# A change to a kernel

A Trainium2 kernel in raw Bass. Each change is traced through the code before it is run; then its result is given, and at the end why.

## The inputs

From the reference program:

~~~python
kernel_name = 'mk_macaron_d1_jaxref_r4_378d84'
~~~

The reference program's inputs, by name, type and shape:

~~~text
L0_attn_x: float32 [4, 1024, 256]
L0_attn_log_dt: float32 [256]
L0_attn_log_A_real: float32 [256, 32]
L0_attn_A_imag: float32 [256, 32]
L0_attn_C_real: float32 [256, 32]
L0_attn_C_imag: float32 [256, 32]
L0_attn_W: float32 [256, 256]
L0_attn_b: float32 [256]
L0_ffn_w1_w: float32 [1024, 256]
L0_ffn_w1_s: float32 [1024]
L0_ffn_w2_w: float32 [1024, 256]
L0_ffn_w2_s: float32 [1024]
L0_ffn_h1_w: float32 [1024, 1024]
L0_ffn_h1_s: float32 [1024]
L0_ffn_h2_w: float32 [1024, 1024]
L0_ffn_h2_s: float32 [1024]
L0_ffn_w3_w: float32 [256, 1024]
L0_ffn_w3_s: float32 [256]
~~~

## The kernel

This version passes the check below. Parts that the changes do not touch are left out, as marked.

~~~python
from contextlib import ExitStack
import concourse.bass as bass
import numpy as np
from concourse import mybir
ALU = mybir.AluOpType
ACT = mybir.ActivationFunctionType
F32 = mybir.dt.float32
F32R = mybir.dt.float32r
I32 = mybir.dt.int32
AX_X = mybir.AxisListType.X
P = 128
B, L, D, N2, HID = 4, 1024, 256, 32, 1024
TOK = L // 2
TILES = 2 * B
ALL = 2 * TILES
J = TOK // P
KD = D // P
KH = HID // P
# ... lines 19 to 25 left out
SEEDS = 10
EXPS = SEEDS // 2
NV, NU = 8, 4
PIECE = 16
PIECES = P // PIECE
SPAN = NU * NV
CHUNK = 2048
LINE = 512
WEIGHTS = (2 * KD + 2 * KH) * HID + KH * D
N_CHUNKS = WEIGHTS // CHUNK
AHEAD = 5
FIRST = {0: slice(0, 128), 1: slice(128, 256), 2: slice(256, 512), 4: slice(512, 1024)}
WARM_UP = (512, 512, 256)
SEVEN_FROM = 13
HALF = TOK // 2
NEAR, FAR = slice(0, HALF), slice(HALF, TOK)
FRONT_CHUNKS = 2
LEAD = 64
# ... lines 44 to 54 left out
def shape_constants():
# ... lines 56 to 70 left out
    half = i // 64
    quarter = np.pi * (2 * i + 1) / 1024
    eighth = [np.pi * (2 * n + 1) / 2048 for n in (i, 255 - i)]
    cols = [c, s, -ci, cd[:, None], sd[:, None],
            np.stack([2.0 * is_re, -2.0 * (1 - is_re), half == 0, half == 1, is_re, 1 - is_re, -is_re], 1),
# ... lines 76 to 78 left out
def at_u(T, k):
    return T * PER_U + k + 1
# ... lines 81 to 84 left out
def seven(T):
    return T >= SEVEN_FROM
def at_pair(T, q):
    return (T - SEVEN_FROM) * 4 + q + 1
def at_block_pair(T, g):
    return (T - SEVEN_FROM) * 2 + g + 1
# ... lines 91 to 99 left out
    if T in (1, 2):
        return 13, 14
    if T in (3, 4):
# ... lines 103 to 109 left out
    if T in (1, 2):
# ... lines 111 to 122 left out
def norm_calls():
    calls = [("early", 0), ("late", 0)]
    for T in range(ALL):
# ... lines 126 to 130 left out
    return {c: n for n, c in enumerate(calls)}
NORMS = norm_calls()
def build(nc, a, out):
    ctx = ExitStack()
    with ctx:
        def sem(name):
            return ctx.enter_context(nc.semaphore(name))
        def scratch(name, shape):
            return nc.dram_tensor(name, shape, F32, kind="Internal").ap()
        x1_d, x2_d = scratch("x1_d", (TILES * TOK, D)), scratch("x2_d", (TILES * TOK, D))
        z2_d = scratch("z2_d", (TILES * TOK, D))
# ... lines 142 to 148 left out
        def zone(start, *tensors):
            made = []
            for name, shape, *dt in tensors:
                made.append(nc.alloc_sbuf_tensor_at(name, shape, dt[0] if dt else F32, offset=base + start))
                start += (size(shape) + 31) // 32 * 32
            assert start <= arena_bytes - 32, (start, arena_bytes)
            return (*made, start)
        scales, small, single, LAST = zone(0, ("scales", [P, 4, KH]), ("small", [P, N_SMALL]), ("single", [P, 4]))
        LAST += (LINE - 64 - base - LAST) % LINE
        w3, FRONT = zone(LAST, ("w3", [P, KH, D], F32R))
        raw_3, _ = zone(LAST, ("raw_3", [P, KH * D]))
        FRONT += 64
        assert (base + FRONT) % LINE == 0
        w1, w2, h1, h2, W0 = zone(FRONT, ("w1", [P, KD, HID], F32R), ("w2", [P, KD, HID], F32R),
                                  ("h1", [P, KH, HID], F32R), ("h2", [P, KH, HID], F32R))
        front, _ = zone(FRONT - LEAD, ("front", [P, 2, 4, 2, HALF], F32R))
        front_f, _ = zone(FRONT - LEAD, ("front_f", [P, 2, 4, 2, HALF]))
        raws, _ = zone(FRONT, ("raws", [P, WEIGHTS - KH * D]))
        assert _ == W0
        s3, ident, flip, X0 = zone(W0, ("s3", [P, D]), ("ident", [P, P]), ("flip", [P, P]))
        assert (base + X0) % LINE == 0
        count, warm, ones, top = (single[:, i:i + 1] for i in range(4))
        hid_a_hi, hid_a_lo, hid_b_hi, hid_b_lo, xin, act_o, gz, Z0 = zone(
            X0, ("hid_a_hi", [P, KH, TOK], F32R), ("hid_a_lo", [P, KH, TOK], F32R),
            ("hid_b_hi", [P, KH, TOK], F32R), ("hid_b_lo", [P, KH, TOK], F32R),
            ("xin", [P, J, D]), ("act_o", [P, ACT_SLOTS, TOK]), ("gz", [P, J, D]))
        HB = X0 + 2 * 4 * KH * TOK
        fifth, _ = zone(X0 + 4 * KH * TOK, ("fifth", [P, KH, TOK]))
        fifth = fifth[:, KH - 2:, FAR]
        T4, T2 = range(2)
        B22, B21, T1, T3 = range(4)
        zf, low, _ = zone(HB, ("zf", [P, KD, TOK]), ("low", [P, CHUNK], I32))
        assert _ <= HB + 4 * KH * TOK
        gated = gz[:, :, :].rearrange("p j d -> p (j d)").rearrange("p (m n) -> p m n", m=2)
        wtop, pair = hid_b_lo[:, KH - 1, 2:3], hid_b_lo[:, KH - 1, 0:2]
        zhi, zlo = hid_b_hi[:, 0:KD], hid_b_lo[:, 0:KD]
        zb, wb, fb, tt, ks, tables, stats, mv, vare, rstd, flags, expo, _ = zone(
            Z0, ("zb", [P, 8, D]), ("wb", [P, 8, D]), ("fb", [P, 8, D]), ("tt", [P, 4, D]),
            ("ks", [P, 2, 4, D]), ("tables", [P, 6, P]), ("stats", [P, J, 6]), ("mv", [P, J, 2]), ("vare", [P, J]),
# ... lines 188 to 203 stand in the diff
        par, _ = zone(TAB0, ("par", [P, 5, P]))
        tmp, ea, ek, er, et, _ = zone(
            Z0, ("tmp", [P, 21, P]), ("ea", [P, SEEDS, P]), ("ek", [P, EXPS, P]), ("er", [P, EXPS, P]),
            ("et", [P, EXPS, P]))
        vre, vim, ure, uim, ZS = zone(
            Z0, ("vre", [P, 2, P, NV]), ("vim", [P, 2, P, NV]), ("ure", [P, 2, P, NU]), ("uim", [P, 2, P, NU]))
        assert _ <= ZS
        sn, cs, x12, _ = zone(ZS, ("sn", [P, SEEDS, P]), ("cs", [P, SEEDS, P]), ("x12", [P, 2, P]))
        assert _ <= TAB0
        xt, et1, et2, _ = zone(ZS, ("xt", [P, 2, P, NU]), ("et1", [P, P, NU]), ("et2", [P, P, NU]))
        gm, tab, gr, pt, _ = zone(ZS, ("gm", [P, PIECE, 2, SPAN]), ("tab", [P, 2, PIECE, SPAN]),
                                  ("gr", [P, PIECE, SPAN]), ("pt", [P, PIECE, SPAN]))
        assert _ <= TAB0
        ct, _ = zone(TAB0, ("ct", [P, 2, P, 3]))
        kt = zb[:, :, :].rearrange("p u d -> p (u d)").rearrange("p (g a r j) -> p a g r j", g=4, j=2, a=A8)
        ps = ctx.enter_context(nc.psum_tensor("ps", [P, 8, 512], F32))
        s_w = {c: sem(f"s_w{c}") for c in range(2, N_CHUNKS)}
        s_first = [sem(f"s_first{n}") for n in range(len(FIRST))]
        s_x0, s_blank, s_zj, s_ztj, s_zfj = (sem(n) for n in ("s_x0", "s_blank", "s_zj", "s_ztj", "s_zfj"))
        s_ident, s_const, s_par, s_taps, s_tab = (sem(n) for n in ("s_ident", "s_const", "s_par", "s_taps", "s_tab"))
        s_placed, s_raw_d, s_raw, s_scales, s_ahead = (sem(n) for n in (
            "s_placed", "s_raw_d", "s_raw", "s_scales", "s_ahead"))
        s_one, s_low, s_wmax, s_wsum, s_flag, s_s3 = (sem(n) for n in (
            "s_one", "s_low", "s_wmax", "s_wsum", "s_flag", "s_s3"))
        s_step, s_arg, s_fun, s_seed, s_copied, s_units, s_tabled, s_turned, s_factor, s_masked = (sem(n) for n in (
            "s_step", "s_arg", "s_fun", "s_seed", "s_copied", "s_units", "s_tabled", "s_turned", "s_factor", "s_masked"))
        s_tap, s_kev, s_kd, s_kt = (sem(n) for n in ("s_tap", "s_kev", "s_kd", "s_kt"))
        s_xg, s_xr, s_xst, s_z2st = (sem(n) for n in ("s_xg", "s_xr", "s_xst", "s_z2st"))
        s_bn, s_mv, s_stat, s_rstd, s_z, s_z2 = (sem(n) for n in ("s_bn", "s_mv", "s_stat", "s_rstd", "s_z", "s_z2"))
        s_half = sem("s_half")
        s_pair = sem("s_pair")
        s_zt, s_zhi, s_zlo, s_u, s_act, s_gate, s_ghi, s_glo, s_hi, s_split, s_o, s_upd, s_x = (sem(n) for n in (
            "s_zt", "s_zhi", "s_zlo", "s_u", "s_act", "s_gate", "s_ghi", "s_glo", "s_hi", "s_split", "s_o", "s_upd",
            "s_x"))
        s_zb, s_dv, s_r4, s_rb, s_ef, s_cpe, s_xe, s_ei, s_sce, s_uvp = (sem(n) for n in (
            "s_zb", "s_dv", "s_r4", "s_rb", "s_ef", "s_cpe", "s_xe", "s_ei", "s_sce", "s_uvp"))
        s_of, s_cpo, s_ab, s_oi, s_sco, s_inv, s_yt, s_tr, s_g, s_pj, s_x2, s_x2st = (sem(n) for n in (
            "s_of", "s_cpo", "s_ab", "s_oi", "s_sco", "s_inv", "s_yt", "s_tr", "s_g", "s_pj", "s_x2", "s_x2st"))
        s_prod, s_pre, s_preo, s_wt, s_xc, s_bias = (sem(n) for n in (
            "s_prod", "s_pre", "s_preo", "s_wt", "s_xc", "s_bias"))
# ... lines 244 to 250 stand in the diff
            "s_p1", "s_p1c", "s_p5", "s_p5c", "s_p6", "s_sum1", "s_sum2", "s_chi"))
        s_ksl = [sem("s_ksl0"), sem("s_ksl1")]
        s_kst = [sem("s_kst0"), sem("s_kst1")]
        block = ctx.enter_context(nc.Block())
        def turned(i):
            return ks[:, i % 2] if i < 6 else tt[:, :, :] if i == 6 else fb[:, 0:4]
        def bank(i, n=1):
            return ps[:, i:i + n, :].rearrange("p a b -> p (a b)")
        def units(i):
            return ps[:, i, :].rearrange("p (u d) -> p u d", u=2)
        def rows(dram, tile):
            return dram[tile * TOK:(tile + 1) * TOK, :].rearrange("(j p) d -> p j d", p=P)
        def chunk(c):
            return slice(c * CHUNK, (c + 1) * CHUNK)
        def raw(c):
            return raws[:, chunk(c)] if c < N_CHUNKS - 1 else raw_3[:, :]
        A11, A12 = h2[:, 0::2, 0:TOK].bitcast(F32), h2[:, 1::2, 0:TOK].bitcast(F32)
        A21, A22 = h2[:, 0::2, TOK:].bitcast(F32), h2[:, 1::2, TOK:].bitcast(F32)
        def alone(q, part):
            return (alone_hi, alone_lo)[q // 2][:, q % 2, part]
        def sum_row(n, q):
            row = (0, 4, 8)[n] + q
            return (sums_hi, sums_lo)[row // 6][:, row % 6]
        def flat_of(t):
            return t[:, :, :].rearrange("p k n -> p (k n)")
        def place(c):
            at = c * CHUNK
            for t in (w1, w2, h1, h2, w3):
                flat = flat_of(t)
                n = flat.shape[1]
                if at < n:
                    return flat[:, at:at + CHUNK]
# ... lines 283 to 293 stand in the diff
                for c in range(first, last):
                    sp.dma_start(raw(c), a["weights"][:, chunk(c)]).then_inc(s_w[c], 16)
            by_columns = lambda t: t[:, 0:2 * CHUNK].rearrange("p (k n) -> p k n", n=HID)
            sp.dma_start(gz[:, 0:2], rows(a["x"], 0)[:, 0:2]).then_inc(s_x0, 16)
            sp.dma_start(gz[:, 2:4], rows(a["x"], 0)[:, 2:4]).then_inc(s_xg, 16)
            sp.dma_start(ident[:, :], a["ident"]).then_inc(s_ident, 16)
            for n, cols in enumerate(FIRST.values()):
                if n == 3:
                    sp.dma_start(scales[:, :, :], a["scales"]).then_inc(s_scales, 16)
                sp.dma_start(by_columns(raws)[:, :, cols], by_columns(a["weights"])[:, :, cols]).then_inc(s_first[n], 16)
            sp.dma_start(s3[:, :], a["w3_s"]).then_inc(s_const, 16)
            sp.dma_start(small[:, :], a["small"]).then_inc(s_const, 16)
            load_weights(2, N_CHUNKS)
            sp.dma_start(par[:, :, :], a["s4d"]).then_inc(s_par, 16)
            sp.dma_start(xin[:, :, :], rows(a["x"], 0)).then_inc(s_xr, 16)
            sp.dma_start(flip[:, :], a["flip"]).then_inc(s_taps, 16)
            sp.wait_ge(s_flag, 1)
            with sp.If(sp.value_load(flag[0:1, 0:1], min_val=0, max_val=0xFFF * P) != 0):
# ... lines 312 to 326 left out
            def load_next(T):
                if T + 1 < ALL:
                    if T + 1 >= TILES and T % 2 == 1:
                        sp.wait_ge(s_x2st, 32 * ((T + 1 - TILES) // 2 + 1))
# ... lines 331 to 344 left out
            def load_taps(c, i):
# ... lines 346 to 349 left out
                else:
                    sp.wait_ge(s_prod, n - 1)
                sp.dma_start(ks[:, i % 2], k_d[:, i]).then_inc(s_ksl[i % 2], 16)
            def load_batch(c):
                if c == 1:
                    sp.wait_ge(s_turn, 8)
                else:
                    sp.wait_ge(s_tr, c - 1)
# ... lines 358 to 360 left out
            def store_batch(c):
                sp.wait_ge(s_x2, c)
                for g in range(2):
                    sp.dma_start(rows(x2_d, 2 * (c - 1) + g), wb[:, g * J:(g + 1) * J]).then_inc(s_x2st, 16)
# ... lines 365 to 372 left out
            for T in range(ALL):
# ... lines 374 to 393 left out
                elif second:
# ... lines 395 to 406 left out
                    if second < B:
# ... lines 408 to 410 left out
                if T == SEVEN_FROM - 2:
# ... lines 412 to 420 left out
        def _(pool):
# ... lines 422 to 425 left out
            def inverse_root(which, tile, blocks=slice(0, J)):
# ... lines 427 to 434 left out
            inverse_root("early", 0, slice(0, 2))
            inverse_root("late", 0, slice(2, J))
# ... lines 437 to 444 left out
            for T in range(5, ALL):
                first, second = first_of(T), second_of(T)
                if second:
# ... lines 448 to 450 left out
                    for g in range(2):
                        half = wb[:, g * J:(g + 1) * J]
                        last = G.tensor_tensor(half, half, bias.unsqueeze(1).to_broadcast([P, J, D]), ALU.add)
# ... lines 454 to 463 left out
        def _(act):
            A = nc.scalar.activation
            def hidden(T, k, func, scale):
                if k < KH:
                    act.wait_ge(s_half, at_gate(T, k))
                else:
                    act.wait_ge(s_u, at_u(T, k))
                if k < ACT_SLOTS:
                    if T:
                        act.wait_ge(s_split, at_split(T - 1, k + PER_U - ACT_SLOTS))
                elif k - ACT_SLOTS < KH:
                    act.wait_ge(s_gate, at_gate(T, k - ACT_SLOTS))
                else:
                    act.wait_ge(s_split, at_split(T, k - ACT_SLOTS))
                source = 2 * (k % 2) if k < KH else bank_of(T, k)
                A(act_o[:, k % ACT_SLOTS], bank(source), func, scale=scale).then_inc(s_act, 1)
            def load_table(func):
                A(warm[:, :], scales[:, 0, 0:1], func)
# ... lines 482 to 496 stand in the diff
                act.dma_start(home.bitcast(F32), staged).then_inc(s_sum_ld[n], 16)
            def operands_high(T, k):
                q, slot = (k - KH) // 2, act_o[:, k % ACT_SLOTS]
                act.wait_ge(s_act, at_u(T, k))
                if k % 2 == 0:
                    A(alone(q, 0), slot[:, FAR], ACT.Copy).then_inc(s_hi_a, 1)
                else:
                    staging_read(act, T, q)
                    A(back[:, q, B22:B21 + 1, 0], slot.rearrange("p (h t) -> p h t", h=2), ACT.Copy).then_inc(s_hi_b, 1)
                    act.wait_ge(s_split, at_split(T, k - 1))
                    A(back[:, q, T1:T3 + 1, 0], back_f[:, q, T1:T3 + 1, 1], ACT.Copy).then_inc(s_hi_t, 1)
                    act.wait_ge(s_t4, at_pair(T, q))
                    A(front[:, :, q, 0], front_f[:, :, q, 1], ACT.Copy).then_inc(s_hi_u, 1)
            def copy_first_product(T, g):
                act.wait_ge(s_p1, at_block_pair(T, g))
                act.wait_ge(s_act, at_u(T, 2 * KH + 4 * g - 1))
# ... lines 513 to 516 left out
            def quadrant(T, k):
# ... lines 518 to 522 left out
                act.wait_ge(s_u, at_u(T, k))
# ... lines 524 to 527 left out
                for i in range(2):
                    last = A(slot[:, i], bank(c)[:, i * HALF:(i + 1) * HALF], ACT.Gelu,
                             scale=scales[:, 3, first + i:first + i + 1])
                last.then_inc(s_act, 1)
                act.wait_ge(s_act, at_u(T, k))
# ... lines 533 to 608 left out
            def gelus(c):
                act.wait_ge(s_tr, c)
                for k in range(KD):
                    for half in range(2):
                        last = A(ga[:, k, half * TOK:(half + 1) * TOK], bank(4 + 2 * k + half), ACT.Gelu)
# ... lines 614 to 620 left out
            def spectral(T, k):
                first, second = first_of(T), second_of(T)
                if T == 3 and k == 21:
                    act.wait_ge(s_tap, PIECES)
                    sums = ps[:, 4:8, :].rearrange("p n c -> p (n c)").rearrange("p (f a b) -> p b a f", a=A8, b=4)
                    homes = wb[:, :, :].rearrange("p u d -> p (u d)").rearrange("p (b a f) -> p b a f", b=4, a=A8)
                    for b in range(4):
                        last = A(homes[:, b], sums[:, b], ACT.Copy)
                    last.then_inc(s_kev, 1)
                if T == 4:
# ... lines 631 to 634 left out
                    for i, after in enumerate((16, 16, 18, 19)):
# ... lines 636 to 642 left out
                    scale_odd(second)
                if second and k == 21:
                    gelus(second)
            def round_weights(c):
                act.wait_ge(s_low, max(c, 1))
                A(place(c), raw(c), ACT.Copy).then_inc(s_placed, 1)
            act.wait_ge(s_one, 1)
            A(warm[:, :], ones[:, :], ACT.Silu)
            z_first()
            act.wait_ge(s_scales, 16)
            for T in range(ALL):
                for m in range(KH):
                    hidden(T, m, ACT.Silu, scales[:, 0, m:m + 1])
                    if m:
                        gated_high(T, m - 1)
# ... lines 658 to 665 stand in the diff
                        round_weights(c)
                if T == 1:
                    sines()
                load_table(ACT.Gelu)
                if T == 0:
                    act.wait_ge(s_arg, 1)
                    A(et[:, 0:2], er[:, 0:2], ACT.Tanh, scale=0.5).then_inc(s_fun, 1)
                for k in range(KH, PER_U):
                    if k >= 2 * KH and seven(T):
                        quadrant(T, k)
                    else:
# ... lines 677 to 687 stand in the diff
                if first_of(T):
                    copy_odd(first_of(T))
        @block.vector
        def _(dve):
            V = nc.vector
            steps = [0]
            def step(ins):
                ins.then_inc(s_step, 1)
                steps[0] += 1
                dve.wait_ge(s_step, steps[0])
            dv = [0]
            def mark(ins):
                ins.then_inc(s_dv, 1)
                dv[0] += 1
            def marked():
# ... lines 703 to 705 left out
            def exp_reduce(x, n, part):
                k_, r_, h = ek[:, 0:n], er[:, 0:n], et[:, 0:n]
                if part == 0:
                    step(V.tensor_scalar(k_, x, LOG2E, 127.0, ALU.mult, ALU.add))
                    step(V.tensor_scalar(k_, k_, 254.0, 0.0, ALU.min, ALU.max))
                if part == 1:
# ... lines 712 to 714 left out
                if part == 2:
                    step(V.tensor_scalar(k_, k_, MAGIC + 127.0, None, ALU.add))
                    return V.tensor_scalar(k_.bitcast(I32), k_.bitcast(I32), 23, None, ALU.logical_shift_left)
# ... lines 718 to 732 left out
            def product(out_, x, y, temp, part):
                (x0, x1), (y0, y1) = x, (y if part == 0 else y[::-1])
                V.tensor_tensor(out_[part], x0, y0, ALU.mult)
                step(V.tensor_tensor(temp, x1, y1, ALU.mult))
                return V.tensor_tensor(out_[part], out_[part], temp, ALU.add if part else ALU.subtract)
            def third_power(re, im):
                return re[:, :, :, 3], im[:, :, :, 3]
            def first_exponents():
                dve.wait_ge(s_par, 16)
                for part in range(3):
                    last = exp_reduce(par[:, 0:2], 2, part)
# ... lines 744 to 748 left out
            def prepare(T, k):
# ... lines 750 to 814 left out
                if T == 1 and k == 19:
                    dve.wait_ge(s_seed, 1)
                    for part in range(2):
                        step(product(third_power(vre, vim), power(0), power(1), ct[:, :, :, 0], part))
                if (T, k) in ((1, 21), (2, 8)):
                    part = 2 - T
# ... lines 821 to 850 left out
            def powers_product(out_, n, x, y, i):
                q = slice(n * PIECE, (n + 1) * PIECE)
# ... lines 853 to 930 left out
            def fold_batch(c):
                dve.wait_ge(s_zb, 32 * c)
                if c > 1:
                    dve.wait_ge(s_x2st, 32 * (c - 1))
                V.tensor_tensor(wb[:, 0:4], zb[:, 0:4], zb[:, 4:8], ALU.add)
                mark(V.tensor_tensor(wb[:, 4:8], zb[:, 0:4], zb[:, 4:8], ALU.subtract))
            def fold_again():
                marked()
                pairs = wb[:, :, :].rearrange("p (t h j) d -> p t h (j d)", t=2, h=2)
                half = lambda i: zb[:, 4 * i:4 * i + 4].rearrange("p (t j) d -> p t (j d)", t=2)
                V.tensor_tensor(half(0), pairs[:, :, 0], pairs[:, :, 1], ALU.add)
                mark(V.tensor_tensor(half(1), pairs[:, :, 0], pairs[:, :, 1], ALU.subtract))
# ... lines 943 to 1012 left out
            def products(c, i):
# ... lines 1014 to 1020 left out
                V.tensor_tensor(tt.rearrange("p (h u) d -> p h (u d)", h=2), x, k_, ALU.mult).then_inc(s_prod, 1)
                dve.wait_ge(s_prod, n + 1)
# ... lines 1023 to 1048 left out
            def gather_odd_again():
                marked()
                both = lambda t: t.rearrange("p (g u) d -> p g (u d)", u=2)
                x = both(wb[:, :, :])
                o = both(fb[:, :, :])
# ... lines 1054 to 1078 left out
            def update(c):
                dve.wait_ge(s_bias, c)
                dve.wait_ge(s_pj, c)
                for g in range(2):
                    half = wb[:, g * J:(g + 1) * J]
                    last = V.tensor_tensor(half, half, bank(4 + 2 * g, 2).rearrange("p (j d) -> p j d", j=J), ALU.add)
# ... lines 1085 to 1160 left out
            def check_first():
                words = raws[:, 0:2 * CHUNK].rearrange("p (t k n) -> p t k n", t=2, k=KD).bitcast(I32)
                into = low[:, :].rearrange("p (k n) -> p k n", k=KD)
                for n, cols in enumerate(FIRST.values()):
                    dve.wait_ge(s_first[n], 16)
                    last = V.tensor_tensor(into[:, :, cols], words[:, 0, :, cols], words[:, 1, :, cols], ALU.bitwise_or)
                last.then_inc(s_low, 1)
            def check_weights(c):
                dve.wait_ge(s_w[c], 16)
                dve.wait_ge(s_low, c - 1)
                V.tensor_tensor(low[:, :], low[:, :], raw(c).bitcast(I32), ALU.bitwise_or).then_inc(s_low, 1)
            def weigh_bits():
                done = N_CHUNKS - 1
                for n in (CHUNK // 2, CHUNK // 4):
                    dve.wait_ge(s_low, done)
                    V.tensor_tensor(low[:, 0:n], low[:, 0:n], low[:, n:2 * n], ALU.bitwise_or).then_inc(s_low, 1)
                    done += 1
                part = low[:, 0:CHUNK // 4]
                dve.wait_ge(s_low, done)
                V.tensor_scalar(part, part, 0xFFF, None, ALU.bitwise_and).then_inc(s_low, 1)
                dve.wait_ge(s_low, done + 1)
                V.tensor_reduce(wtop, part, AX_X, ALU.max).then_inc(s_wmax, 1)
            def gate(T, m):
                dve.wait_ge(s_act, at_u(T, m))
                dve.wait_ge(s_u, at_u(T, m))
# ... lines 1186 to 1195 left out
            def split(T, k):
                hi, lo = (hid_b_hi, hid_b_lo) if k < 2 * KH else (hid_a_hi, hid_a_lo)
                source = act_o[:, k % ACT_SLOTS]
                dve.wait_ge(s_act, at_u(T, k))
# ... lines 1200 to 1202 left out
            def even_block(T, k):
                q, slot = (k - KH) // 2, act_o[:, k % ACT_SLOTS]
                dve.wait_ge(s_act, at_u(T, k))
# ... lines 1206 to 1210 left out
            def odd_block(T, k):
                q, n = (k - KH) // 2, at_pair(T, (k - KH) // 2)
                even, slot = act_o[:, (k - 1) % ACT_SLOTS], act_o[:, k % ACT_SLOTS]
                dve.wait_ge(s_act, at_u(T, k))
# ... lines 1215 to 1220 left out
                V.tensor_tensor(back[:, q, T1:T3 + 1, 1], back_f[:, q, T1:T3 + 1, 1],
                                back[:, q, T1:T3 + 1, 0].bitcast(F32), ALU.subtract).then_inc(s_lo_t, 1)
# ... lines 1223 to 1226 left out
                V.tensor_tensor(back[:, q, B22:B21 + 1, 1], slot.rearrange("p (h t) -> p h t", h=2),
                                back[:, q, B22:B21 + 1, 0].bitcast(F32), ALU.subtract).then_inc(s_split, 1)
            def both_of(i):
                return bank(i).rearrange("p (m t) -> p m t", m=2)
            def first_sum(T, g):
                dve.wait_ge(s_p6, at_block_pair(T, g))
                if g:
                    dve.wait_ge(s_act, at_u(T, 2 * KH + 2))
                dve.wait_ge(s_p5c, at_block_pair(T, g))
                V.tensor_tensor(both_of(2), both_of(3), fifth, ALU.add).then_inc(s_sum1, 1)
            def second_sum(T, g):
                dve.wait_ge(s_u, at_u(T, 2 * KH + 4 * g + 1))
                V.tensor_tensor(both_of(1), both_of(3), fifth, ALU.add).then_inc(s_sum2, 1)
            def quadrant_low(T, k):
                g, c = divmod(k - 2 * KH, 4)
                first, tokens = 2 * g + (0, 4, 0, 4)[c], (FAR, NEAR, NEAR, FAR)[c]
                dve.wait_ge(s_chi, (T - SEVEN_FROM) * KH + k - 2 * KH + 1)
# ... lines 1244 to 1291 stand in the diff
                V.tensor_tensor(zlo.rearrange("p k n -> p (k n)"), bank(0, 2),
                                zhi.rearrange("p k n -> p (k n)").bitcast(F32), ALU.subtract).then_inc(s_zlo, 1)
            V.memset(act_o[:, 0], 0.0).then_inc(s_blank, 1)
            dve.wait_ge(s_one, 1)
            V.tensor_copy(pair, ones[:, :].to_broadcast([P, 2])).then_inc(s_pair, 1)
            dve.wait_ge(s_x0, 16)
            norm_half("early", range(0, 2))
            dve.wait_ge(s_xg, 16)
            norm_half("late", range(2, J))
            finish_half("early", range(0, 2))
            finish_half("late", range(2, J))
            check_first()
            for T in range(ALL):
                if T == 0:
                    dve.wait_ge(s_ztj, J)
# ... lines 1307 to 1329 left out
                for k in range(KH, 2 * KH if seven(T) else PER_U):
# ... lines 1331 to 1336 left out
                    if T == SEVEN_FROM and k == KH + 6:
# ... lines 1338 to 1344 left out
                        beside(k + 1)
                        second_sum(T, g)
                        quadrant_low(T, k)
                        quadrant_low(T, k + 1)
                        beside(k + 2)
                        quadrant_low(T, k + 2)
                        beside(k + 3)
                        quadrant_low(T, k + 3)
                if T + 1 < ALL:
                    z_low(T + 1)
                if T == 4:
                    turn(6)
                    turn(7)
                if first_of(T):
                    spectrum_odd(first_of(T))
# ... lines 1360 to 1365 stand in the diff
                    dve.wait_ge(s_s3, 1)
                if T < ALL - 1:
                    dve.wait_ge(s_o, T + 1)
                    V.tensor_tensor(gz[:, :, :], bank(2, 2).rearrange("p (j d) -> p j d", j=J),
                                    s3[:, :].unsqueeze(1).to_broadcast([P, J, D]), ALU.mult).then_inc(s_upd, 1)
                    dve.wait_ge(s_upd, T + 1)
                    dve.wait_ge(s_xr, 16 * (T + 1))
                    V.tensor_tensor(xin[:, :, :], xin[:, :, :], gz[:, :, :], ALU.add).then_inc(s_x, 1)
            dve.wait_ge(s_xr, 16 * ALL)
            for j in range(J):
                dve.wait_ge(s_o, ALL + j)
                V.tensor_tensor(gz[:, j], ps[:, 4 + j, 0:D], s3[:, :], ALU.mult).then_inc(s_upd, 1)
                dve.wait_ge(s_upd, ALL + j)
                V.tensor_tensor(xin[:, j], xin[:, j], gz[:, j], ALU.add).then_inc(s_x, 1)
        @block.tensor
        def _(pe):
# ... lines 1382 to 1400 left out
            def product(o, weight, cols, act_, n, dt, after=None):
                for k in range(n):
                    if after:
                        after(k)
                    for i, part in enumerate(act_):
                        last = MM(o, weight[:, k, cols].bitcast(dt), part[:, k].bitcast(dt),
# ... lines 1407 to 1410 left out
            def first_products():
                pe.wait_ge(s_first[0], 16)
                for half in range(2):
                    pe.wait_ge(s_zfj, 2 * half + 2)
                    at = slice(half * 2 * P, (half + 1) * 2 * P)
                    for c in range(2):
                        last = product(bank(c)[:, at], first(c), slice(0, P), (zf[:, :, at],), KD, F32)
                        if half and c == 0:
                            last.then_inc(s_half, 1)
                last.then_inc(s_u, 1)
            def layer_one(T, m, dt):
                if T == 0 and m in FIRST:
                    pe.wait_ge(s_first[list(FIRST).index(m)], 16)
                if m == 0:
                    pe.wait_ge(s_zhi, T)
                    pe.wait_ge(s_zlo, T)
                    if seven(T):
                        pe.wait_ge(s_rw, 32 * (T - SEVEN_FROM))
# ... lines 1429 to 1431 left out
                else:
                    pe.wait_ge(s_act, at_u(T, m - 2))
                cols, o = slice(m * P, (m + 1) * P), 2 * (m % 2)
# ... lines 1435 to 1438 left out
                product(bank(o + 1), w2 if T else first(1), cols, z_parts, KD, dt).then_inc(s_u, 1)
            def of_hidden(k):
                weight, source = (h1, (hid_a_hi, hid_a_lo)) if k < 2 * KH else (h2, (hid_b_hi, hid_b_lo))
                return weight, slice(k % KH * P, (k % KH + 1) * P), source
            def hidden(T, k, dt):
                if k < KH + 4:
                    pe.wait_ge(s_gate, at_gate(T, KH - 2 + (k - KH) // 2))
                elif T or k >= KH + 6:
                    pe.wait_ge(s_act, at_u(T, k - 4))
# ... lines 1448 to 1453 left out
                product(bank(bank_of(T, k)), weight, cols, source, KH, dt, ready).then_inc(s_u, 1)
# ... lines 1455 to 1484 left out
            def layer_three(T, dt):
                for j in range(J):
                    if j % 2 == 0:
                        pe.wait_ge(s_act, at_u(T, PER_U - 2 + j // 2))
                    o = ps[:, 2 + j // 2, (j % 2) * D:(j % 2 + 1) * D]
                    for n, k in enumerate(order_of_blocks(T, j)):
                        if j == 0 or j == 2 and seven(T):
                            block_ready(T, j, k)
                        for i, part in enumerate((hid_a_hi, hid_a_lo)):
                            last = MM(o, part[:, k, j * P:(j + 1) * P].bitcast(dt), w3[:, k].bitcast(dt),
                                      start=(n == 0 and i == 0), stop=(n == KH - 1 and i == 1))
                last.then_inc(s_o, 1)
            def square_product(o, weight, operand, begin, dt, ready=None):
                for q in range(4):
                    if ready:
                        ready(q)
                    for part in range(2):
                        for i in range(2):
                            last = MM(bank(o)[:, i * HALF:(i + 1) * HALF], weight(q, i).bitcast(dt),
                                      operand(q, part).bitcast(dt), start=begin and q == i == part == 0,
                                      stop=q == 3 and part == 1, skip_group_check=True)
                return last
            def seven_products(T, g, dt):
                n = at_block_pair(T, g)
                at = lambda low, i: slice(low * TOK + (2 * g + i) * P, low * TOK + (2 * g + i + 1) * P)
# ... lines 1510 to 1512 left out
                of = lambda operands, n: lambda q, part: (operands[:, n, q, part] if operands is front else operands[:, q, n, part])
# ... lines 1514 to 1517 left out
                pe.wait_ge(s_act, at_u(T, KH + 4) if g == 0 else at_u(T, 2 * KH))
                square_product(0, even(0), alone, True, dt, since(s_lo_a)).then_inc(s_p1, 1)
                pe.wait_ge(s_act, at_u(T, KH + 5) if g == 0 else at_u(T, 2 * KH + 1))
                if T == SEVEN_FROM and g == 0:
                    pe.wait_ge(s_sum_ld[0], 16)
                square_product(1, summed(0), of(back, T1), True, dt, since(s_lo_t)).then_inc(s_p5, 1)
                pe.wait_ge(s_p1c, n)
                if T == SEVEN_FROM and g == 0:
                    pe.wait_ge(s_sum_ld[1], 32)
                square_product(3, summed(1), of(front, T2), False, dt, since(s_lo_u)).then_inc(s_p6, 1)
                between(T, k + 1)
                square_product(0, odd(0), of(back, B21), False, dt,
                               (lambda q: pe.wait_ge(s_split, at_split(T, KH + 2 * q + 1))) if g == 0 else None
                               ).then_inc(s_u, 1)
                pe.wait_ge(s_sum1, n)
                if T == SEVEN_FROM and g == 0:
                    pe.wait_ge(s_sum_ld[3], 16)
                square_product(3, even(1), of(back, T3), False, dt).then_inc(s_u, 1)
# ... lines 1536 to 1541 stand in the diff
                square_product(3, odd(1), of(front, T4), False, dt).then_inc(s_u, 1)
            def layer_three_last(dt):
                T = ALL - 1
                pe.wait_ge(s_x2, B)
                for j in range(J):
                    for n, k in enumerate(order_of_blocks(T, j)):
                        block_ready(T, j, k)
                        for i, part in enumerate((hid_a_hi, hid_a_lo)):
                            last = MM(ps[:, 4 + j, 0:D], part[:, k, j * P:(j + 1) * P].bitcast(dt), w3[:, k].bitcast(dt),
                                      start=(n == 0 and i == 0), stop=(n == KH - 1 and i == 1))
                    last.then_inc(s_o, 1)
            def multiply_taps(n):
                pe.wait_ge(s_masked, n + 1)
                for i in range(PIECE):
                    r, g = divmod(n * PIECE + i, 4)
# ... lines 1557 to 1561 left out
            def mirror_taps():
                pe.wait_ge(s_kt, 16 * 4)
                pe.wait_ge(s_taps, 16)
                for n, i in enumerate((1, 3, 5, 7)):
# ... lines 1566 to 1598 left out
            def forward_odd(c):
# ... lines 1600 to 1604 left out
                for i, t in enumerate((C4, S4, C4, S4)):
                    whole(4 + i, t, wb[:, 2 * i:2 * i + 2], s_of if i == 3 else None)
            def inverse_odd(c):
                pe.wait_ge(s_preo, c)
                for i, t in enumerate((C4, S4, C4, S4)):
                    whole(4 + i, t, fb[:, 2 * i:2 * i + 2], s_oi if i == 3 else None)
            def transpose_y(c):
# ... lines 1612 to 1616 left out
                last.then_inc(s_tr, 1)
            def project(c):
# ... lines 1619 to 1624 left out
                last.then_inc(s_pj, 1)
# ... lines 1626 to 1635 left out
                if first and k == 20:
                    inverse_even(first)
                if second and k == 15:
                    inverse_odd(second)
                if second and k == 22:
                    transpose_y(second)
            def between(T, k):
                if (T, k) in MULTIPLIED:
                    multiply_taps(MULTIPLIED[T, k])
                spectral(T, k)
            def two_layers(T, dt, made=0):
                if T:
                    for m in range(KH):
                        spectral(T, m)
                        layer_one(T, m, dt)
# ... lines 1651 to 1657 stand in the diff
                for T in tiles:
                    if T != from_:
                        two_layers(T, dt, made if T == 0 else 0)
                    if seven(T):
                        for g in range(2):
                            seven_products(T, g, dt)
                    else:
                        if T == 0:
                            pe.wait_ge(s_placed, N_CHUNKS)
                        for k in range(2 * KH, PER_U):
                            between(T, k)
                            hidden(T, k, dt)
                    if first_of(T):
                        forward_odd(first_of(T))
                    if second_of(T):
                        project(second_of(T))
                    if T + 1 < ALL:
                        pe.wait_ge(s_act, at_u(T, PER_U - 3))
# ... lines 1676 to 1688 left out
            long_weights = pe.value_load(flag[0:1, 0:1], min_val=0, max_val=0xFFF * P)
            with pe.If(long_weights == 0):
                for k in range(KH, KH + AHEAD):
                    hidden_end(k, s_u)
                feed_forward(range(SEVEN_FROM), F32R, AHEAD, from_=None)
                two_layers(SEVEN_FROM, F32R)
            with pe.Else():
# ... lines 1696 to 1698 left out
                feed_forward(range(SEVEN_FROM), F32, from_=None)
                two_layers(SEVEN_FROM, F32)
            pe.wait_ge(s_flag_2, 1)
            long_sums = pe.value_load(flag_2[0:1, 0:1], min_val=0, max_val=2 * 0xFFF * P)
            with pe.If(long_sums == 0):
                feed_forward(range(SEVEN_FROM, ALL), F32R, from_=SEVEN_FROM)
            with pe.Else():
                feed_forward(range(SEVEN_FROM, ALL), F32, from_=SEVEN_FROM)
def spectrum_at(i):
    return slice(2 * i, 2 * i + 2) if i < 4 else slice(2 * (i - 4), 2 * (i - 4) + 2)
NAMES = {"x": (TILES * TOK, D), "weights": (P, WEIGHTS), "scales": (P, 4, KH), "w3_s": (P, D),
# ... lines 1710 to 1713 left out
def kernel(**inputs):
# ... lines 1715 to 1720 left out
    lay = {"x": s("x")[:, order].reshape(TILES * TOK, D)}
# ... lines 1722 to 1724 left out
    rows_ = lambda m: np.broadcast_to(m.reshape(2, 1, P, N2).transpose(0, 1, 3, 2), (2, 2, N2, P)).reshape(P, P)
    ldt = np.broadcast_to(s("log_dt")[:, None], (D, N2))
    lay["s4d"] = np.stack([rows_(m) for m in (ldt, s("log_A_real"), s("A_imag"), s("C_real"), s("C_imag"))], 1)
# ... lines 1728 to 1736 left out
    out = nc.dram_tensor("out_x", (TILES * TOK, D), F32, kind="ExternalOutput").ap()
    build(nc, a, out)
    r = _run(nc, [arrays], core_ids=[0])
    y = r.results[0]["out_x"].reshape(B, L, D)
    back = np.empty(L, np.int64)
    back[order] = np.arange(L)
    return y[:, back]
~~~

## The check

Each version is built for the chip and then run in the instruction-level simulator with its race detector on. The run must end, and the outputs must be finite and agree with the reference within bounds. A version can fail by a data race, a semaphore race, a deadlock, NaN or inf, wrong values, a read of memory that it has not written, or a refusal by the build. The simulator fills memory that was never written with NaN and refuses most reads of bytes that still belong to an earlier tile. The race detector takes semaphore waits and drains, with what follows from them, as order. Queue order serves between TensorE's matmuls and transposes, except in the row-tile case below; on another engine it does not order a compute instruction's write after an earlier compute instruction's read, whatever the distance. It also counts as data races, when nothing orders them, two engines on one PSUM bank and 32-partition quadrant, reads included; two matmuls from different row tiles of one tiling mode into one bank and quadrant; and two Pool instructions in which different Q7 cores both read or both write the same 16 partitions, the cores being counted from each operand's start partition. A wait on an engine's compute instruction covers its earlier compute instructions. Most reads of SBUF or PSUM bytes last written under another tensor's name are refused, padding included.

## Change 1, to the kernel above

~~~diff
--- before.py
+++ after.py
@@ -188,16 +188,16 @@
             ("rstd", [P, J]), ("flags", [P, 2], I32), ("expo", [P, J]))
         flag, flag_2 = flags[:, 0:1], flags[:, 1:2]
         AT = Z0 + (LINE - LEAD) % LINE
-        back, BITS = zone(AT, ("back", [P, 4, 4, 2, HALF], F32R))
+        back, _ = zone(AT, ("back", [P, 4, 4, 2, HALF], F32R))
         back_f, _ = zone(AT, ("back_f", [P, 4, 4, 2, HALF]))
-        raw_1, raw_2, raw_4, raw_s3, _ = zone(Z0, *((n, [P, 4, TOK]) for n in ("raw_1", "raw_2", "raw_4", "raw_s3")))
-        assert _ <= BITS
-        bits, _ = zone(BITS, ("bits", [P, CHUNK // 2], I32))
+        raw_2, _ = zone(Z0, ("raw_2", [P, 4, TOK]))
+        raw_4, _ = zone(_ + 4 * CHUNK, ("raw_4", [P, 4, TOK]))
+        raw_1, bits, _ = zone(_ + 4 * CHUNK // 2, ("raw_1", [P, 4, TOK]), ("bits", [P, TOK], I32))
         alone_hi, sums_hi, _ = zone(HB, ("alone_hi", [P, 2, 2, HALF], F32R), ("sums_hi", [P, 6, TOK], F32R))
         alone_lo, sums_lo, _ = zone(_, ("alone_lo", [P, 2, 2, HALF], F32R), ("sums_lo", [P, 6, TOK], F32R))
         assert _ == HB + 2 * 4 * KH * TOK
+        raw_s3, _ = zone(_ - 4 * CHUNK, ("raw_s3", [P, 4, TOK]))
         TAB0 = Z0 + 4 * D * (8 + 8 + 8 + 4 + 8)
-        assert BITS + 2 * CHUNK <= TAB0 + 4 * 6 * P
         C2F, S2F, C2T, S2T, C4, S4 = range(6)
         ga = fb[:, :, :].rearrange("p u d -> p (u d)").rearrange("p (k t) -> p k t", k=KD)
         wt, bias = tt[:, 0:KD], tt[:, KD]
@@ -244,7 +244,7 @@
         s_mir, s_l1k, s_turn, s_kfin = (sem(n) for n in ("s_mir", "s_l1k", "s_turn", "s_kfin"))
         s_front, s_rw, s_spare, s_top, s_topsum, s_flag_2 = (sem(n) for n in (
             "s_front", "s_rw", "s_spare", "s_top", "s_topsum", "s_flag_2"))
-        s_sum_ld = [sem(f"s_sum_ld{n}") for n in range(4)]
+        s_sum_ld = [sem(f"s_sum_ld{n}") for n in range(5)]
         s_hi_a, s_lo_a, s_t1, s_t2, s_t4, s_hi_b, s_hi_t, s_lo_t, s_hi_u, s_lo_u = (sem(n) for n in (
             "s_hi_a", "s_lo_a", "s_t1", "s_t2", "s_t4", "s_hi_b", "s_hi_t", "s_lo_t", "s_hi_u", "s_lo_u"))
         s_p1, s_p1c, s_p5, s_p5c, s_p6, s_sum1, s_sum2, s_chi = (sem(n) for n in (
@@ -283,11 +283,14 @@
                 at -= n
         def staging_read(engine, T, q):
             if T == SEVEN_FROM:
-                engine.wait_ge(s_spare, (10, 12, 14, 15)[q])
+                engine.wait_ge(s_spare, (13, 20, 23, 23)[q])
                 if q == 0:
+                    engine.wait_ge(s_x2st, 32 * B)
+                    engine.wait_ge(s_sum_ld[1], 32)
+                if q in (1, 2):
+                    engine.wait_ge(s_sum_ld[2 * q], 16)
+                if q == 3:
                     engine.wait_ge(s_sum_ld[0], 16)
-                if q < 3:
-                    engine.wait_ge(s_sum_ld[q + 1], (32, 16, 16)[q])
         @block.sync
         def _(sp):
             def load_weights(first, last):
@@ -482,15 +485,17 @@
             def issue(home, source, done):
                 act.wait_ge(s_front, 16 * FRONT_CHUNKS)
                 act.dma_start(home.bitcast(F32), source).then_inc(done, 16)
-            def place_sum(n):
-                act.wait_ge(s_spare, 2 * n + 2)
+            def place_sum(n, half=0):
+                act.wait_ge(s_spare, (2, 7, 16 + 3 * half, 9)[n])
                 if n == 0:
                     issue_sum(n, sums_hi[:, 0:4], raw_1[:, :])
                 if n == 1:
                     issue_sum(n, sums_hi[:, 4:6], raw_2[:, 0:2])
                     issue_sum(n, sums_lo[:, 0:2], raw_2[:, 2:4])
                 if n == 2:
-                    issue_sum(n, sums_lo[:, 2:6], raw_4[:, :])
+                    if half == 0:
+                        act.wait_ge(s_sum_ld[3], 16)
+                    issue_sum(2 + 2 * half, sums_lo[:, 2 + 2 * half:4 + 2 * half], raw_4[:, 2 * half:2 * half + 2])
                 if n == 3:
                     issue_sum(n, A21, raw_s3[:, :])
             def issue_sum(n, home, staged):
@@ -658,8 +663,8 @@
                     if T == 0 and 2 <= m < KH - 1:
                         round_weights(m)
                     prepare(T, m)
-                    if T == SEVEN_FROM and m in (2, 3, 5, 6):
-                        place_sum((2, 3, 5, 6).index(m))
+                    if T == SEVEN_FROM and m == 1:
+                        place_sum(2)
                 gated_high(T, KH - 1)
                 if T == 0:
                     for c in (7, 0, 1, 8, 9, 10):
@@ -677,11 +682,18 @@
                         hidden(T, k, ACT.Gelu, scales[:, k // KH + 1, k % KH:k % KH + 1])
                     if k < 2 * KH and seven(T):
                         operands_high(T, k)
+                    if T == SEVEN_FROM and k == KH:
+                        place_sum(2, 1)
                     prepare(T, k)
                     spectral(T, k)
                 load_table(ACT.Silu)
+                if T == SEVEN_FROM - 1:
+                    place_sum(0)
+                    place_sum(1)
                 if T + 1 < ALL:
                     z_high(T + 1)
+                if T == SEVEN_FROM - 1:
+                    place_sum(3)
                 if T == 4:
                     for i in (4, 5, 6, 7):
                         finish_taps(i)
@@ -1244,48 +1256,57 @@
                 V.tensor_tensor(hid_a_lo[:, first:first + 2, tokens],
                                 act_o[:, k % ACT_SLOTS].rearrange("p (m t) -> p m t", m=2),
                                 hid_a_hi[:, first:first + 2, tokens].bitcast(F32), ALU.subtract).then_inc(s_split, 1)
+            def spare(n):
+                if n > 1:
+                    dve.wait_ge(s_spare, n - 1)
+            def sum_half(n, out, half, a_, b_, op):
+                spare(n)
+                part = slice(2 * half, 2 * half + 2)
+                V.tensor_tensor(out[:, part], a_[:, part], b_[:, part], op).then_inc(s_spare, 1)
+            def join_bits(n, words, rows_):
+                for i, row in enumerate(rows_):
+                    spare(n + i)
+                    V.tensor_tensor(bits[:, :], bits[:, :] if n > 3 or i else words[:, 0].bitcast(I32),
+                                    words[:, row].bitcast(I32), ALU.bitwise_or).then_inc(s_spare, 1)
             def sums_of_weights(T, k):
-                def sums(first, n=1):
-                    for step in range(first, first + n):
-                        if step == 0:
-                            dve.wait_ge(s_pj, B)
-                        if step == 2:
-                            dve.wait_ge(s_x2st, 32 * B)
-                        if step:
-                            dve.wait_ge(s_spare, step)
-                        part = slice(step % 2 * 2, step % 2 * 2 + 2)
-                        out, a_, b_, op = ((raw_1, A21, A22, ALU.add), (raw_2, raw_1, A11, ALU.subtract),
-                                           (raw_4, A12, raw_2, ALU.subtract), (raw_s3, A11, A21, ALU.subtract))[step // 2]
-                        V.tensor_tensor(out[:, part], a_[:, part], b_[:, part], op).then_inc(s_spare, 1)
-                def join_bits(first, n=1):
-                    words = lambda i: (raw_1, raw_2, raw_4, raw_s3)[i // 2][:, i % 2 * 2:i % 2 * 2 + 2].bitcast(I32)
-                    both = bits[:, :].rearrange("p (k n) -> p k n", k=2)
-                    for i in range(first, first + n):
-                        dve.wait_ge(s_spare, 7 + i)
-                        V.tensor_tensor(both, words(0) if i == 1 else both, words(i), ALU.bitwise_or).then_inc(s_spare, 1)
-                def fold_bits(n):
-                    dve.wait_ge(s_spare, {512: 15, 256: 16}[n])
-                    V.tensor_tensor(bits[:, 0:n], bits[:, 0:n], bits[:, n:2 * n], ALU.bitwise_or).then_inc(s_spare, 1)
-                if T != SEVEN_FROM:
-                    return
-                if k < 5:
-                    sums((0, 2, 4, 5, 7)[k], (2, 2, 1, 2, 1)[k])
-                if 5 <= k < 11:
-                    join_bits((1, 3, 4, 5, 6, 7)[k - 5], 2 if k == 5 else 1)
-                if k == 11:
-                    fold_bits(512)
-                if k == 12:
-                    fold_bits(256)
-                    few = bits[:, 0:256]
-                    dve.wait_ge(s_spare, 17)
-                    V.tensor_scalar(few, few, 0xFFF, None, ALU.bitwise_and).then_inc(s_spare, 1)
-                if k == 13:
-                    dve.wait_ge(s_spare, 18)
-                    V.tensor_reduce(top, bits[:, 0:256], AX_X, ALU.max).then_inc(s_top, 1)
+                if T == SEVEN_FROM - 1:
+                    if k == 20:
+                        dve.wait_ge(s_prod, 8 * B)
+                        for half in range(2):
+                            sum_half(1 + half, raw_1, half, A21, A22, ALU.add)
+                    if k == 21:
+                        join_bits(3, raw_1, (1, 2, 3))
+                        dve.wait_ge(s_tr, B)
+                        sum_half(6, raw_2, 0, raw_1, A11, ALU.subtract)
+                    if k == 22:
+                        sum_half(7, raw_2, 1, raw_1, A11, ALU.subtract)
+                    if k == 23:
+                        dve.wait_ge(s_u, at_u(T, k))
+                        for half in range(2):
+                            sum_half(8 + half, raw_s3, half, A11, A21, ALU.subtract)
+                        join_bits(10, raw_2, range(4))
+                        join_bits(14, raw_s3, (0, 1))
+                if T == SEVEN_FROM:
+                    if k == 8:
+                        join_bits(18, raw_s3, (2, 3))
+                        join_bits(20, raw_4, (0, 1))
+                    if k == 10:
+                        join_bits(22, raw_4, (2, 3))
+                        few = bits[:, 0:256]
+                        spare(24)
+                        V.tensor_tensor(few, few, bits[:, 256:TOK], ALU.bitwise_or).then_inc(s_spare, 1)
+                        spare(25)
+                        V.tensor_scalar(few, few, 0xFFF, None, ALU.bitwise_and).then_inc(s_spare, 1)
+                        spare(26)
+                        V.tensor_reduce(top, few, AX_X, ALU.max).then_inc(s_top, 1)
+            def sums_behind_update():
+                dve.wait_ge(s_pj, B)
+                for half in range(2):
+                    sum_half(16 + half, raw_4, half, A12, raw_2, ALU.subtract)
             def second_flag():
                 dve.wait_ge(s_topsum, 1)
                 V.tensor_copy(flag_2[0:1, :], ps[0:1, 4, 0:1]).then_inc(s_spare, 1)
-                dve.wait_ge(s_spare, 19)
+                dve.wait_ge(s_spare, 26)
                 V.tensor_tensor(flag_2[0:1, :], flag_2[0:1, :], flag[0:1, :], ALU.add).then_inc(s_flag_2, 1)
             def z_low(T):
                 dve.wait_ge(s_zhi, T)
@@ -1360,6 +1381,8 @@
                     spectrum_odd_again(first_of(T))
                 if second_of(T):
                     update(second_of(T))
+                if T == SEVEN_FROM - 1:
+                    sums_behind_update()
                 if T == 0:
                     dve.wait_ge(s_const, 32)
                     V.tensor_scalar(s3[:, :], s3[:, :], 0.5, None, ALU.mult).then_inc(s_s3, 1)
@@ -1536,6 +1559,7 @@
                 between(T, k + 2)
                 if T == SEVEN_FROM and g == 0:
                     pe.wait_ge(s_sum_ld[2], 16)
+                    pe.wait_ge(s_sum_ld[4], 16)
                 square_product(2, summed(2), of(back, B22), False, dt).then_inc(s_u, 1)
                 between(T, k + 3)
                 pe.wait_ge(s_sum2, n)
@@ -1651,7 +1675,7 @@
                 for k in range(KH + made, 2 * KH):
                     between(T, k)
                     hidden(T, k, dt)
-                    if T == SEVEN_FROM and k == KH + 6:
+                    if T == SEVEN_FROM and k == KH + 4:
                         pe.wait_ge(s_top, 1)
                         MM(ps[0:1, 4, 0:1], top, ones, start=True, stop=True).then_inc(s_topsum, 1)
             def feed_forward(tiles, dt, made=0, from_=0):
~~~

### Trace

1. Hunks, in order.
 - Staging: `raw_2` at Z0, `raw_4` at Z0+16384, `raw_1` at Z0+28672, `bits` shrunk to [P,512] at Z0+36864, `raw_s3` in the last 8192 bytes of the hid_b_lo area.
 - `s_sum_ld` gets a fifth semaphore.
 - `staging_read` gets thresholds 13, 20, 23, 23 and other load waits.
 - `place_sum` gets thresholds 2, 7, 16/19, 9, and a second half for n = 2.
 - Scalar calls move to the end of T=12, plus T=13 m=1 and k=8.
 - Vector sums are renumbered on `s_spare` and mostly moved to T=12, with `sums_behind_update`; `second_flag` waits 26.
 - Tensor waits `s_sum_ld[4]`; the `top` matmul moves from k=14 to k=12.

2. Layout in bytes from Z0: zb 0–8192, wb –16384, fb –24576, tt –28672, ks –36864, tables –39936 (512 per row). So `raw_2` = zb, `raw_4` = fb, `raw_1` = ks exactly, and `bits` 36864–38912 covers table rows C2F, S2F, C2T, S2T, leaving C4 and S4. `back` is 448–33216 and does not reach `bits`. In hid_b_lo, `alone_lo` is 0–4096, `sums_lo` rows 0–1 are 4096–8192, and rows 2–5 are 8192–16384, which is `raw_s3`. Rows 2,3 of `sums_lo` equal `raw_s3` rows 0,1; rows 4,5 equal rows 2,3.

3. Values of `s_spare`. T=12: k=20 gives 1, 2; k=21 joins 3, 4, 5 then sum 6; k=22 gives 7; k=23 gives 8, 9, joins 10–13 and 14, 15. After the update: 16, 17. T=13: k=8 gives 18, 19 and 20, 21; k=10 gives 22, 23, fold 24, mask 25, and the reduce goes to `s_top`. `second_flag` copies, making 26, and waits 26. Each `spare(n)` waits n−1, so `spare(26)` waits 25, the mask. The counts agree, with a single incrementing engine, so no semaphore race.

4. First join: `bits[:, :] if n > 3 or i else words[:, 0]`. With n=3, i=0 it reads rows 0 and 1 of `raw_1`, never old `bits`. For n=10, 14, 18, 20, 22 it reads `bits`. Rows covered: `raw_1` 0–3, `raw_2` 0–3, `raw_s3` 0–3, `raw_4` 0–3. All 16 rows enter the flag, and shapes are [P,512] throughout.

5. Is ks free at k=20? `dve.wait_ge(s_prod, 8 * B)` waits 32 products, the readers of ks, and each product has already met its load. Can 32 be reached by then? `inverse_odd` sits at tensor k=15 behind `s_preo`, ahead of that iteration's hidden product, so the splits of k≥16 already lie beyond the products. It closes.

6. Are the four even tables free when `bits` is written? `inverse_odd` and `forward_odd` read only C4 and S4. The even inverse is at k=20 of the batch's first tile, before `forward_odd`, whose result the Vector engine needs before its odd products. A wait on a later tensor instruction covers the earlier reads.

7. zb is overwritten by sum 6 after `dve.wait_ge(s_tr, B)`. Could that hang? The transposes are issued at tensor k=22, before that product. Reaching it needs the products of k=20 and 21, which wait for `s_act` of 16 and 17. The Scalar engine waits the same `s_tr` in `gelus` at k=21, so the stop at this point is not new in kind. Where the Vector engine's `s_yt` work sits relative to this call, and the call itself, are in left-out lines; the old guard `if T != SEVEN_FROM: return` suggests a call for every tile.

8. fb: `sums_behind_update` waits `s_pj` ≥ B, after the projection that reads `ga`. `raw_4` = A12 − `raw_2`, with `raw_2` done at 7. No zb or fb writer for a later batch is printed.

9. `raw_s3` lies over hid_b_lo rows 4–7, read by tensor products to k=23. `dve.wait_ge(s_u, at_u(T, k))` at k=23 closes that. `zlo` is rows 0–1, disjoint.

10. `place_sum(0)` and `(1)` write hid_b bytes by DMA. The Scalar loop has passed `act.wait_ge(s_u, at_u(T, k))` for k=23, so every reader of hid_b is done. Sources: `raw_1` at 2, `raw_2` at 7. Row mapping: 0–3, 4–5 plus 6–7, matching `sum_row`.

11. `place_sum(3)` overwrites A21 at 9. Readers of A21 are sums 1, 2, 8, 9 and tensor T=12, all behind 9. Vector reaches 9 before `z_low(13)`, so no cycle with `z_high(13)`.

12. `place_sum(2)`, half 0: the target is `raw_s3` rows 0,1. Its DMA read is waited for by `s_sum_ld[3]`, its joins 14, 15 lie under 16, and `raw_4` half 0 is 16. Half 1: joins of rows 2,3 are 18, 19, and the threshold is 19. As for hanging: at T=13 m=1 the Scalar engine waits for 16, which needs only T=12 work. At k=8 it waits for 19 after `operands_high(T, 8)`, so `even_block` already has its `s_act` and `s_hi_a`. Both waits can be met.

13. `back` over staging, as a question: q=0 waits only 13, yet sums 16, 17 read `raw_2`. The Scalar engine has already waited 19 at k=8, and the Vector engine's join 18 waits 17 by semaphore, so both writers are ordered. The DMA is `s_sum_ld[1]` ≥ 32, and wb is `s_x2st` ≥ 32·B. q=1, 8640–16832, touches only row 0 of `raw_4`: join 20 and load 2. q=2 covers the rest: 23, load 4, load 2 from q=1. q=3 touches `raw_1`: load 0. For DMA the Trainium skill's DMA page makes the full completion count the only order, and each wait uses it. s_spare 20 comes at k=8 and 23 at k=10, ahead of k=11 and 13.

14. Tensor `summed(2)` now waits both loads. The `top` matmul at k=12 waits `s_top` from Vector k=10, which needs no product after 12. Bank 4 was last read in `update(4)`, ahead of `s_top`; the waits of k=8–15 fit a rotation over banks 0–3, though `bank_of` is left out. The PSUM page's collision rule is met through `s_top`.

15. Operands are SBUF two-input adds and bitwise ops on I32 views, legal for the Vector engine. The fp32 names read (`raw_*`) are written under the same names first, and `sums_*` by DMA under theirs.

16. No fault is found. The riskiest access is the DMA into `sums_lo[:, 2:6]` over `raw_s3`, closed by `act.wait_ge(s_spare, (2, 7, 16 + 3 * half, 9)[n])` with the `s_sum_ld[3]` wait. The residue is the left-out call position at k=21. The forecast is that the version will pass.

Verdict before the run: it passes the check (chance of passing: 82 in 100).

### Result

The version passed the check. It also gave the right result on a Trainium2 chip.

## Why change 1 passed

A near version failed with a data race:

~~~text
RaceCondition: Single-core race (core 0)
READ(raw_2_88) without proper synchronization with prior op WRITE(back_f_87) which is DVE instruction #1591, but this READ is only synchronized with DVE instructions through #1590.
Prior Instruction I-5462 : DVE TensorTensor wait:S[s_sum_ld1]>=32 out=[dt.float32@back_f_87_set+1280:[[8192, 128], [1, 256]]] in=[dt.float32@act_o_69_set+1024:[[1536, 128], [1, 256]], dt.float32@act_o_69_set+1280:[[1536, 128], [1, 256]]] op=AluOpType.subtract  update:S[s_t1]++1
[cut]
~~~

From that version to this one (the hunks that bear on the fault; 5 others are left out):

~~~diff
--- before.py
+++ after.py
@@ -1289,5 +1289,5 @@
                 if T == SEVEN_FROM:
                     if k == 8:
-                        sum_half(19, raw_4, 1, A12, raw_2, ALU.subtract)
+                        join_bits(18, raw_s3, (2, 3))
                         join_bits(20, raw_4, (0, 1))
                     if k == 10:
@@ -1301,7 +1301,7 @@
                         V.tensor_reduce(top, few, AX_X, ALU.max).then_inc(s_top, 1)
             def sums_behind_update():
-                join_bits(16, raw_s3, (2, 3))
                 dve.wait_ge(s_pj, B)
-                sum_half(18, raw_4, 0, A12, raw_2, ALU.subtract)
+                for half in range(2):
+                    sum_half(16 + half, raw_4, half, A12, raw_2, ALU.subtract)
             def second_flag():
                 dve.wait_ge(s_topsum, 1)
~~~

The riskiest overlap is `back`, which starts 448 bytes after Z0, over `raw_2`, which fills 0–8192. The guard in `staging_read` for q = 0 is only `s_spare` ≥ 13 plus DMA waits, yet sums 16 and 17 still read `raw_2`.

The near version put sum 19, `sum_half(19, raw_4, 1, A12, raw_2, ALU.subtract)`, at T=13, k=8. Its message names a Vector write at `back_f` element 1280, which is q 0, T1, part 1: bytes 5568–6592 from Z0. The input starts at `act_o` element 1024; its row of 1536 elements is three slots, so this is slot 2, hence k=8. The cut message does not name the reader. It is likely sum 19, whose `raw_2` half is 4096–8192. Its own `spare(19)` waits only for 18, an increment from before the T1 write, so it does not order the read after that write; coming after it in issue order, the read would also have met overwritten bytes.

This version forms both halves in `sums_behind_update`, at the end of T=12, and puts a join of `raw_s3` at k=8 instead. After it the same engine issues the `gz` multiply and meets `dve.wait_ge(s_upd, T + 1)`. By the check's rule that a wait on an engine's compute instruction covers its earlier compute instructions, both reads of `raw_2` are complete before T=13 begins. That rule and the printed code decide the case.

The trace in hindsight. Step 13 asked the deciding question but closed it with a wrong line: "the Vector engine's join 18 waits 17 by semaphore, so both writers are ordered". The T1 write belongs to k=8, and the near run shows it ahead of the `raw_2` read in that slot, so join 18 most likely comes after the write too. The ordering line is `dve.wait_ge(s_upd, T + 1)`, value 13, after sums 16 and 17. The Scalar half of that step holds.

The byte ranges and `s_spare` counts recount correctly. Step 7 rested on the left-out call position at k=21 and step 14 on the left-out `bank_of`; the pass shows no fault there in the simulator.

To carry over. When staging is laid under a later operand buffer and the guard count is lower than the last staging read, find a completed wait that covers that read (or, on the engine that made the read, an explicit drain) between that read and the first overwrite on each writing engine, including writes earlier in the same loop slot.
